# Prefetching one more activation tile of the next image in the criss-cross attention kernel's sync-engine load schedule

A Trainium2 kernel in raw Bass, reviewed for correctness before it was run.

## The reference

~~~python
import numpy as np
import jax
import jax.numpy as jnp
def _softmax(x, axis=-1):
    return jax.nn.softmax(x, axis=axis)
def _gelu(x):
    return jax.nn.gelu(x, approximate=True)
def _silu(x):
    return jax.nn.silu(x)
def _sigmoid(x):
    return jax.nn.sigmoid(x)
def _layernorm(x, axis=-1, eps=1e-5):
    m = jnp.mean(x, axis=axis, keepdims=True)
    v = jnp.var(x, axis=axis, keepdims=True)
    return (x - m) / jnp.sqrt(v + eps)
def _scatter_add(tgt, idx, src, axis=0):
    return tgt.at[idx].add(src)
def _segment_sum(src, seg, n):
    return jax.ops.segment_sum(src, seg, n)
kernel_name = 'mk_conv_seq_d1_conv_nhwc512_d753d5'
def setup_inputs(seed: int = 0):
    np.random.seed(seed)
    _w = jnp.asarray
    def _rec_inputs():
        import jax
        import jax.numpy as jnp
        _gk = jax.random.key(seed)
        x = -9.26e-05 + 0.9999 * jax.random.normal(jax.random.fold_in(_gk, 1), (8, 96, 96, 512), jnp.float32)
        return x
    x = _rec_inputs()
    def _L0_conv_setup():
        import jax, jax.numpy as jnp
        import numpy as np
        NEG_INF = -1e+30
        def _cc_attention(q, k, v):
            B, H, W, _ = q.shape
            sv = jnp.einsum('bhwc,bgwc->bhwg', q, k)
            eye = jnp.eye(H, dtype=bool)[:, None, :]
            sv = jnp.where(eye, NEG_INF, sv)
            sh = jnp.einsum('bhwc,bhuc->bhwu', q, k)
            a = jax.nn.softmax(jnp.concatenate([sv, sh], axis=-1), axis=-1)
            av, ah = (a[..., :H], a[..., H:H + W])
            yv = jnp.einsum('bhwg,bgwc->bhwc', av, v)
            yh = jnp.einsum('bhwu,bhuc->bhwc', ah, v)
            return yv + yh
        key = jax.random.key(seed)
        ks = jax.random.split(key, 7)
        B, H, W, C = (8, 96, 96, 512)
        c = C // 8
        s = lambda n: 1.0 / np.sqrt(n)
        return {'x': jax.random.normal(ks[0], (B, H, W, C), jnp.float32), 'Wq': jax.random.normal(ks[1], (C, c), jnp.float32) * s(C), 'bq': jnp.zeros((c,), jnp.float32), 'Wk': jax.random.normal(ks[2], (C, c), jnp.float32) * s(C), 'bk': jnp.zeros((c,), jnp.float32), 'Wv': jax.random.normal(ks[3], (C, C), jnp.float32) * s(C), 'bv': jnp.zeros((C,), jnp.float32), 'gamma': jnp.float32(0.5)}
    _L0_conv_all = _L0_conv_setup()
    _L0_conv_in = {k: v for k, v in _L0_conv_all.items() if k in ('Wq', 'bq', 'Wk', 'bk', 'Wv', 'bv', 'gamma', )}
    del _L0_conv_all
    return {
        "x": x,
        "L0_conv_Wq": _L0_conv_in["Wq"],
        "L0_conv_bq": _L0_conv_in["bq"],
        "L0_conv_Wk": _L0_conv_in["Wk"],
        "L0_conv_bk": _L0_conv_in["bk"],
        "L0_conv_Wv": _L0_conv_in["Wv"],
        "L0_conv_bv": _L0_conv_in["bv"],
        "L0_conv_gamma": _L0_conv_in["gamma"],
    }
def reference(x, L0_conv_Wq, L0_conv_bq, L0_conv_Wk, L0_conv_bk, L0_conv_Wv, L0_conv_bv, L0_conv_gamma):
    import jax
    import jax.numpy as jnp
    def _L0_conv_ref(x, Wq, bq, Wk, bk, Wv, bv, gamma):
        import jax, jax.numpy as jnp
        import numpy as np
        NEG_INF = -1e+30
        def _cc_attention(q, k, v):
            B, H, W, _ = q.shape
            sv = jnp.einsum('bhwc,bgwc->bhwg', q, k)
            eye = jnp.eye(H, dtype=bool)[:, None, :]
            sv = jnp.where(eye, NEG_INF, sv)
            sh = jnp.einsum('bhwc,bhuc->bhwu', q, k)
            a = jax.nn.softmax(jnp.concatenate([sv, sh], axis=-1), axis=-1)
            av, ah = (a[..., :H], a[..., H:H + W])
            yv = jnp.einsum('bhwg,bgwc->bhwc', av, v)
            yh = jnp.einsum('bhwu,bhuc->bhwc', ah, v)
            return yv + yh
        q = jnp.einsum('bhwc,cd->bhwd', x, Wq) + bq
        k = jnp.einsum('bhwc,cd->bhwd', x, Wk) + bk
        v = jnp.einsum('bhwc,cd->bhwd', x, Wv) + bv
        y = _cc_attention(q, k, v) * gamma
        return y + x
    def _gn(v, G=32, eps=1e-5):
        B_, H_, W_, C_ = v.shape
        g = v.reshape(B_, H_, W_, G, C_ // G)
        m = jnp.mean(g, axis=(1, 2, 4), keepdims=True)
        s = jnp.var(g, axis=(1, 2, 4), keepdims=True)
        return ((g - m) / jnp.sqrt(s + eps)).reshape(v.shape)
    def _ln_c(v, eps=1e-6):
        m = jnp.mean(v, axis=-1, keepdims=True)
        s = jnp.var(v, axis=-1, keepdims=True)
        return (v - m) / jnp.sqrt(s + eps)
    def _ln_t(v, eps=1e-5):
        m = jnp.mean(v, axis=-1, keepdims=True)
        s = jnp.var(v, axis=-1, keepdims=True)
        return (v - m) / jnp.sqrt(s + eps)
    def _to_tokens(v):
        B_, H_, W_, C_ = v.shape
        return v.reshape(B_, H_ * W_, C_)
    def _from_tokens(t, like):
        return t.reshape(like.shape)
    x = _L0_conv_ref(x, L0_conv_Wq, L0_conv_bq, L0_conv_Wk, L0_conv_bk, L0_conv_Wv, L0_conv_bv, L0_conv_gamma)
    return x
_drawn_inputs = setup_inputs
def setup_inputs(seed=0):
    import zlib
    import numpy as np
    out = dict(_drawn_inputs(seed))
    spreads = {'L0_conv_bq': (0.0, 0.1), 'L0_conv_bk': (0.0, 0.1), 'L0_conv_bv': (0.0, 0.1)}
    factors = {}
    for name, (base, spread) in spreads.items():
        noise = np.random.default_rng([zlib.crc32(name.encode()), seed]).standard_normal(out[name].shape)
        drawn = base * np.exp(spread * noise) if base else spread * noise
        out[name] = jnp.asarray(drawn.astype(out[name].dtype))
    for name, factor in factors.items():
        out[name] = (out[name] * factor).astype(out[name].dtype)
    return out
~~~

## The kernel before

This version passed the check below.

~~~python
import concourse.bass as bass
from concourse import mybir
from contextlib import ExitStack
FP32 = mybir.dt.float32
FP32R = mybir.dt.float32r
ALU = mybir.AluOpType
ACT = mybir.ActivationFunctionType
AX = mybir.AxisListType
NEG_INF = -1e30
class At:
    def __init__(self, group, n, pair, buf, known):
        self.g, self.n, self.pair, self.buf, self.known = group, n, pair, buf, known
    def past(self, k):
        return self.known is None or self.known >= k
def pipeline(eng, image, count, steps):
    leads = [lead for lead, _ in steps]
    start = 2 - min(leads)
    start += start % 2
    end = count - max(leads)
    end -= (end - start) % 2
    def turn(t, j):
        for lead, step in steps:
            i = t + lead
            if j is None:
                if 0 <= i < count:
                    step(At(i, image * count + i, image * (count // 2) + i // 2, i % 2, i))
            else:
                step(At(j * 2 + i, image * count + j * 2 + i, image * (count // 2) + j + i // 2, i % 2, None))
    for t in range(-max(leads), start):
        turn(t, None)
    with eng.Fori(0, (end - start) // 2) as j:
        turn(start, j)
        turn(start + 1, j)
    for t in range(end, count - min(leads)):
        turn(t, None)
def criss_cross_attention(nc, x, w_q, b_q, w_k, b_k, w_v_in, b_v, gamma, out):
    B, H, W, C = x.shape
    D = w_q.shape[1]
    P = 128
    assert H == W and 2 * D == P and C % P == 0
    L = W
    KC = C // P
    R = 4
    GR = H // R
    TOK = R * W
    T = TOK // P
    S = 3
    GC = W // S
    PARTS = (slice(0, 2), slice(2, S))
    x_tiles = x.rearrange("b (g r) w c -> (b g) (r w) c", r=R).rearrange("n (p t) c -> n p t c", t=T)
    out_tiles = out.rearrange("b (g r) w c -> (b g) (r w) c", r=R).rearrange("n (p t) c -> n p t c", t=T)
    x_rows = x.rearrange("b (g r) w c -> (b g) w r c", r=R)
    x_cols = x.rearrange("b h (g s) c -> b g h s c", s=S)
    e_scratch = nc.dram_tensor("row_exps", (B * GR, W, R * L), FP32, kind="Internal").ap()
    wv_scratch = nc.dram_tensor("wv_parts", (2, P, KC, C), FP32, kind="Internal").ap()
    KIB = 1024
    base = 16512
    mixed_at = base
    kq_at = mixed_at + 4 * KC * H * W
    free_at = kq_at + 4 * H * W
    def at(offset, name, shape, dtype=FP32):
        return nc.alloc_sbuf_tensor_at(name, shape, dtype, offset=offset)
    class Place:
        def __init__(self, offset, end):
            self.offset, self.end = offset, end
        def tensor(self, name, shape, dtype=FP32):
            size = 4
            for n in shape[1:]:
                size *= n
            t = at(self.offset, name, shape, dtype)
            self.offset += (size + 31) // 32 * 32
            assert self.offset <= self.end, (name, self.offset, self.end)
            return t
    end_of_sbuf = 229344
    keep = Place(free_at, end_of_sbuf)
    ident = keep.tensor("ident", [P, P])
    diag = keep.tensor("diag", [L, L])
    bias_out = keep.tensor("bias_out", [P, C])
    bias_k = keep.tensor("bias_k", [P, 1])
    bias_q = keep.tensor("bias_q", [P, 1])
    gam = keep.tensor("gam", [P, 1])
    w_kq = [keep.tensor(f"w_kq_{part}", [P, KC, P], FP32R) for part in ("hi", "lo")]
    nmax_row = keep.tensor("nmax_row", [W, H])
    sum_row = keep.tensor("sum_row", [W, H])
    nmax_row_t = keep.tensor("nmax_row_t", [H, W])
    sum_row_t = keep.tensor("sum_row_t", [H, W])
    factor = keep.tensor("factor", [H, W])
    free_at = keep.offset
    mixed = at(mixed_at, "mixed", [P, KC, H * W])
    a = Place(mixed_at, kq_at)
    xa = [a.tensor(f"xa{i}", [P, T, C]) for i in range(2)]
    xt_hi = [a.tensor(f"xt_hi{i}", [P, KC, TOK], FP32R) for i in range(2)]
    xt_lo = [a.tensor(f"xt_lo{i}", [P, KC, TOK], FP32R) for i in range(2)]
    q_rows = [a.tensor(f"q_rows{i}", [D, TOK]) for i in range(2)]
    e_rows = [a.tensor(f"e_rows{i}", [W, R, L]) for i in range(2)]
    wv_raw = a.tensor("wv_raw", [P, KC, C])
    wv_parts = [a.tensor(f"wv_parts_{part}", [P, KC, C], FP32R) for part in ("hi", "lo")]
    w_kq_raw = a.tensor("w_kq_raw", [P, KC, P])
    kq = at(kq_at, "kq", [P, H * W])
    c = Place(kq_at, kq_at + 4 * H * W)
    mix_hi = [c.tensor(f"mix_hi{i}", [P, KC, P], FP32R) for i in range(2)]
    mix_lo = [c.tensor(f"mix_lo{i}", [P, KC, P], FP32R) for i in range(2)]
    assert c.offset - kq_at >= 4 * 4 * TOK
    w_v = [c.tensor(f"w_v_{part}", [P, KC, C], FP32R) for part in ("hi", "lo")]
    xo = [c.tensor(f"xo{i}", [P, T, C]) for i in range(2)]
    b = Place(free_at, end_of_sbuf)
    q_cols = [b.tensor(f"q_cols{i}", [P, S, H]) for i in range(2)]
    free_early = [b.offset]
    xc = [b.tensor("xc0", [P, S, C])]
    p_cols = [b.tensor(f"p_cols{i}", [H, S, L]) for i in range(2)]
    free_early.append(b.offset)
    pt_cols = [b.tensor(f"pt_cols{i}", [P, S * H]) for i in range(2)]
    per_query = b.tensor("per_query", [H, 8, 2, S])
    nmax_col, nmax, gap, sum_col, shrink, row_part, total, inv = (
        [per_query[:, i, j, :] for j in range(2)] for i in range(8))
    xc.append(b.tensor("xc1", [P, S, C]))
    v = Place(*free_early)
    e_in = [v.tensor(f"e_in{i}", [W, R, L]) for i in range(2)]
    factor_t = v.tensor("factor_t", [W, H])
    xr = [v.tensor(f"xr{r}", [W, C]) for r in range(2)]
    v = Place(free_early[1], end_of_sbuf)
    xr += [v.tensor(f"xr{r}", [W, C]) for r in range(2, R)]
    pt_rows = [v.tensor(f"pt_rows{i}", [L, R * W]) for i in range(2)]
    ctx = ExitStack()
    bank = [ctx.enter_context(nc.psum_tensor(f"bank{i}", [P, 512], FP32)) for i in range(8)]
    def sem(name):
        return ctx.enter_context(nc.semaphore(name))
    def sems(name, n):
        return [sem(f"{name}{i}") for i in range(n)]
    w_kq_loaded = sem("w_kq_loaded")
    w_v_loaded = sem("w_v_loaded")
    zeroed = sem("zeroed")
    consts_made = sem("consts_made")
    wv_scaled = sem("wv_scaled")
    wv_kept = sem("wv_kept")
    wv_hi_made = sem("wv_hi_made")
    wv_lo_made = sem("wv_lo_made")
    w_hi_made = sem("w_hi_made")
    w_lo_made = sem("w_lo_made")
    stored = sems("stored", 2)
    xa_loaded = sems("xa_loaded", 2)
    xt_made = sems("xt_made", KC)
    xt_hi_made = sems("xt_hi_made", KC)
    xt_lo_made = sems("xt_lo_made", KC)
    kq_made = sem("kq_made")
    kq_kept = sem("kq_kept")
    q_rows_made = sem("q_rows_made")
    row_scores_made = sem("row_scores_made")
    row_max_made = sem("row_max_made")
    row_exps_made = sem("row_exps_made")
    row_exps_kept = sems("row_exps_kept", 2)
    nmax_turned = sem("nmax_turned")
    nmax_t_made = sem("nmax_t_made")
    sum_turned = sem("sum_turned")
    sum_t_made = sem("sum_t_made")
    factor_turned = sem("factor_turned")
    factor_t_made = sem("factor_t_made")
    wv_loaded = sem("wv_loaded")
    xc_loaded = [sems(f"xc_loaded_from{cols.start}_", 2) for cols in PARTS]
    q_cols_made = sem("q_cols_made")
    padded = sem("padded")
    col_scores_made = sem("col_scores_made")
    col_scores_masked = sem("col_scores_masked")
    col_max_made = sem("col_max_made")
    joint_max_made = sem("joint_max_made")
    gap_made = sem("gap_made")
    shrink_made = sem("shrink_made")
    row_part_made = sem("row_part_made")
    total_made = sem("total_made")
    inv_made = sem("inv_made")
    factor_made = sem("factor_made")
    p_cols_made = sem("p_cols_made")
    p_cols_turned = sem("p_cols_turned")
    pt_cols_made = sem("pt_cols_made")
    col_mixed = sems("col_mixed", S)
    col_kept = sems("col_kept", S)
    xr_loaded = sems("xr_loaded", R)
    e_in_loaded = sems("e_in_loaded", 2)
    xo_loaded = sems("xo_loaded", 2)
    p_rows_made = sem("p_rows_made")
    p_rows_turned = sem("p_rows_turned")
    pt_rows_made = sem("pt_rows_made")
    row_mixed = sems("row_mixed", R)
    row_added = sems("row_added", R)
    mix_hi_made = sems("mix_hi_made", T)
    mix_lo_made = sems("mix_lo_made", T)
    projected = sems("projected", T)
    xo_biased = sem("xo_biased")
    out_made = sems("out_made", T)
    A_XT, A_KQ, A_S = 0, 4, 6
    B_Z, B_PT, B_S = 0, 4, (3, 5)
    B_NMAX, B_SUM, B_F = 4, 6, 7
    C_Z, C_PT, C_Y = 0, 4, 5
    block = ctx.enter_context(nc.Block())
    @block.sync
    def _(sp):
        for k in range(2):
            src, dst = ((w_k, w_kq_raw[:, :, 0:D]), (w_q, w_kq_raw[:, :, D:P]))[k]
            sp.dma_start(dst, src.rearrange("(k p) d -> p k d", p=P)).then_inc(w_kq_loaded, 16)
        def load_xa(n, pair, buf, late):
            if late:
                sp.wait_ge(xt_made[KC - 1], n - 1)
            sp.dma_start(xa[buf][:, :, :], x_tiles[n]).then_inc(xa_loaded[buf], 16)
        load_xa(0, 0, 0, False)
        sp.dma_start(bias_k[0:D, :], b_k.rearrange("(d o) -> d o", o=1)).then_inc(w_kq_loaded, 16)
        sp.dma_start(bias_q[D:P, :], b_q.rearrange("(d o) -> d o", o=1)).then_inc(w_kq_loaded, 16)
        load_xa(1, 0, 1, False)
        sp.dma_start(gam[:, :], gamma.rearrange("(o n) -> o n", o=1).to_broadcast([P, 1])).then_inc(stored[0], 16)
        sp.dma_start(bias_out[:, :], b_v.rearrange("(o n) -> o n", o=1).to_broadcast([P, C])).then_inc(stored[1], 16)
        sp.dma_start(wv_raw[:, :, :], w_v_in.rearrange("(k p) n -> p k n", p=P)).then_inc(w_v_loaded, 16)
        load_xa(2, 1, 0, True)
        def load_xc(image, at):
            for cols, loaded in zip(PARTS, xc_loaded):
                if at.past(2):
                    sp.wait_ge(col_mixed[cols.stop - 1], at.n - 1)
                sp.dma_start(xc[at.buf][0:H, cols, :], x_cols[image, at.g][:, cols, :]).then_inc(loaded[at.buf], 16)
        with sp.Fori(0, B) as image:
            def load_next_xa(at):
                if at.known == 4:
                    for i in range(2):
                        sp.wait_ge(stored[i], image * (GR // 2 * 16) + 16)
                if at.past(3):
                    load_xa(at.n, at.pair, at.buf, True)
            def keep_exps(at):
                sp.wait_ge(row_exps_made, at.n + 1)
                sp.dma_start(e_scratch[at.n], e_rows[at.buf][:, :, :].rearrange("w r l -> w (r l)")).then_inc(
                    row_exps_kept[at.buf], 16)
            def load_first_xc(at):
                if at.known in (2, 3):
                    g = at.known - 2
                    load_xc(image, At(g, image * GC + g, image * (GC // 2), g, g))
            pipeline(sp, image, GR, [(3, load_next_xa), (0, load_first_xc), (-2, keep_exps)])
            def load_w_v(part, half):
                chunks = slice(half * KC // 2, (half + 1) * KC // 2)
                sp.dma_start(w_v[part][:, chunks, :].bitcast(FP32), wv_scratch[part][:, chunks, :]).then_inc(
                    wv_loaded, 16)
            def load_w_v_hi(at, half):
                if at.known == GC - 1:
                    if half == 0:
                        sp.wait_ge(col_scores_made, (image + 1) * GC)
                        sp.wait_ge(wv_kept, 2 * 16)
                    load_w_v(0, half)
            pipeline(sp, image, GC, [(3, lambda at: load_w_v_hi(at, 0)), (2, lambda at: load_w_v_hi(at, 1)),
                                     (2, lambda at: load_xc(image, at) if at.past(2) else None)])
            def store_out(at):
                sp.wait_ge(out_made[T - 1], at.n + 1)
                sp.dma_start(out_tiles[at.n], xo[at.buf][:, :, :]).then_inc(stored[at.buf], 16)
            def load_xr(at):
                for r in range(R):
                    if at.known == 0 and r % 2 == 0:
                        sp.wait_ge(col_mixed[S - 1], (image + 1) * GC - 1 + r // 2)
                    if at.past(1):
                        sp.wait_ge(row_mixed[r], at.n)
                    sp.dma_start(xr[r][:, :], x_rows[at.n][:, r, :]).then_inc(xr_loaded[r], 16)
                    if at.known == 0 and r == 1:
                        load_w_v(1, 1)
            def load_exps(at):
                if at.known == 0:
                    load_w_v(1, 0)
                    sp.wait_ge(col_mixed[S - 1], (image + 1) * GC - 1)
                if at.past(2):
                    sp.wait_ge(p_rows_turned, at.n - 1)
                sp.dma_start(e_in[at.buf][:, :, :].rearrange("w r l -> w (r l)"), e_scratch[at.n]).then_inc(
                    e_in_loaded[at.buf], 16)
            def load_xo(at):
                if at.past(2):
                    sp.wait_ge(stored[at.buf], at.pair * 16 + 16)
                sp.dma_start(xo[at.buf][:, :, :], x_tiles[at.n]).then_inc(xo_loaded[at.buf], 16)
            def load_first_xa(at):
                if at.known == GR - 1:
                    following = ((image + 1) % B) * GR
                    for i in range(2):
                        load_xa(following + i, None, i, False)
                    sp.wait_ge(xt_made[KC - 1], (image + 1) * GR + 1)
                    load_xa(following + 2, None, 0, False)
            pipeline(sp, image, GR, [(-1, store_out), (2, load_xr), (4, load_exps), (1, load_xo),
                                     (1, load_first_xa)])
        for i in range(2):
            sp.wait_ge(stored[i], 16 + B * (GR // 2 * 16))
            sp.wait_ge(xa_loaded[i], (B * (GR // 2) + 2 - i) * 16)
    @block.gpsimd
    def _(pool):
        nc.gpsimd.memset(ident[:, :], 0.0)
        nc.gpsimd.memset(diag[:, :], 0.0).then_inc(zeroed, 1)
        pool.wait_ge(zeroed, 1)
        nc.gpsimd.affine_select(out=ident[:, :], in_=ident[:, :], compare_op=ALU.not_equal, fill=1.0, base=0,
                                pattern=[[-1, P]], channel_multiplier=1)
        nc.gpsimd.affine_select(out=diag[:, :], in_=diag[:, :], compare_op=ALU.not_equal, fill=NEG_INF, base=0,
                                pattern=[[-1, L]], channel_multiplier=1).then_inc(consts_made, 1)
        pads = [bias_k[D:P, :]] + [pad for i in range(2) for pad in (q_cols[i][D:P, :, :], pt_cols[i][L:P, :],
                                                                     xc[i][H:P, :, :])]
        pool.wait_ge(consts_made, 1)
        for i, pad in enumerate(pads):
            nc.gpsimd.memset(pad, 0.0).then_inc(padded, 1)
            pool.wait_ge(padded, i + 1)
        pool.wait_ge(stored[0], 16)
        pool.wait_ge(stored[1], 16)
        pool.wait_ge(w_v_loaded, 16)
        nc.gpsimd.tensor_scalar(bias_out[:, :], bias_out[:, :], gam[:, :], None, ALU.mult)
        nc.gpsimd.tensor_scalar(wv_raw[:, :, :], wv_raw[:, :, :], gam[:, :], None, ALU.mult).then_inc(wv_scaled, 1)
        pool.wait_ge(wv_scaled, 1)
        nc.gpsimd.tensor_copy(wv_parts[0][:, :, :], wv_raw[:, :, :]).then_inc(wv_hi_made, 1)
        pool.wait_ge(wv_hi_made, 1)
        nc.gpsimd.tensor_tensor(wv_parts[1][:, :, :], wv_raw[:, :, :], wv_parts[0][:, :, :].bitcast(FP32),
                                ALU.subtract).then_inc(wv_lo_made, 1)
        for i, made in enumerate((wv_hi_made, wv_lo_made)):
            pool.wait_ge(made, 1)
            pool.dma_start(wv_scratch[i], wv_parts[i][:, :, :].bitcast(FP32)).then_inc(
                wv_kept, 16)
        with pool.Fori(0, B) as image:
            def keep_q_cols(at):
                if at.known == 0:
                    pool.wait_ge(kq_kept, (image + 1) * GR)
                if at.past(2):
                    pool.wait_ge(col_scores_made, at.n - 1)
                nc.gpsimd.tensor_tensor(q_cols[at.buf][0:D, :, :], kq[D:P, :].rearrange("d (h w) -> d w h", w=W)[
                    :, bass.ds(at.g * S, S), :], bias_q[D:P, :].unsqueeze(2).to_broadcast([D, S, H]),
                    ALU.add).then_inc(q_cols_made, 1)
            pipeline(pool, image, GC, [(0, keep_q_cols)])
            def add_bias(at):
                pool.wait_ge(xo_loaded[at.buf], (at.pair + 1) * 16)
                for t in range(T):
                    last = nc.gpsimd.tensor_tensor(xo[at.buf][:, t, :], xo[at.buf][:, t, :], bias_out[:, :], ALU.add)
                last.then_inc(xo_biased, 1)
            pipeline(pool, image, GR, [(0, add_bias)])
    @block.tensor
    def _(pe):
        def turn(dst, src, n):
            return nc.tensor.transpose(dst, src, ident[0:n, 0:n])
        def three_passes(dst, lhs, rhs):
            order = [(k, i, j) for k in range(KC) for i, j in ((0, 0), (0, 1), (1, 0))]
            for k, i, j in order:
                last = nc.tensor.matmul(dst, lhs(i, k), rhs(j, k), start=(k, i, j) == order[0],
                                        stop=(k, i, j) == order[-1])
            return last
        def stay_warm(products, idle):
            for _ in range(products):
                nc.tensor.matmul(bank[idle][:, 0:TOK], w_kq[0][:, 0, :],
                                 w_kq[0][:, 0:3, :].rearrange("p k n -> p (k n)"), start=True, stop=True)
        pe.wait_ge(consts_made, 1)
        pe.wait_ge(w_lo_made, 1)
        def turn_x(at):
            pe.wait_ge(xa_loaded[at.buf], (at.pair + 1) * 16)
            for k in range(KC):
                if at.past(1):
                    pe.wait_ge(xt_lo_made[k], at.n)
                for t in range(T):
                    last = turn(bank[A_XT + k][:, t * P:(t + 1) * P], xa[at.buf][:, t, k * P:(k + 1) * P], P)
                last.then_inc(xt_made[k], 1)
        turn_x(At(0, 0, 0, 0, 0))
        with pe.Fori(0, B) as image:
            def project_kq(at):
                for k in range(KC):
                    pe.wait_ge(xt_lo_made[k], at.n + 1)
                if at.past(2):
                    pe.wait_ge(kq_kept, at.n - 1)
                three_passes(bank[A_KQ + at.buf][:, 0:TOK], lambda i, k: w_kq[i][:, k, :],
                             lambda j, k: (xt_hi, xt_lo)[j][at.buf][:, k, :]).then_inc(kq_made, 1)
            def score_rows(at):
                if at.known == GR - 1:
                    stay_warm(4, A_XT)
                pe.wait_ge(kq_kept, at.n + 1)
                pe.wait_ge(q_rows_made, at.n + 1)
                if at.past(2):
                    pe.wait_ge(row_exps_made, at.n - 1)
                for r in range(R):
                    last = nc.tensor.matmul(bank[A_S + at.buf][0:W, r * L:(r + 1) * L],
                                            q_rows[at.buf][:, r * W:(r + 1) * W],
                                            kq[0:D, bass.ds(at.g * TOK + r * W, W)], start=True, stop=True)
                last.then_inc(row_scores_made, 1)
            def turn_next_x(at):
                if at.known != 0:
                    turn_x(at)
            pipeline(pe, image, GR, [(1, turn_next_x), (0, project_kq),
                                     (-1, score_rows)])
            def turn_stats(at):
                if at.known == 0:
                    pe.wait_ge(row_max_made, (image + 1) * GR)
                    turn(bank[B_NMAX][0:H, 0:W], nmax_row[:, :], W).then_inc(nmax_turned, 1)
                if at.known == 1:
                    pe.wait_ge(row_exps_made, (image + 1) * GR)
                    turn(bank[B_SUM][0:H, 0:W], sum_row[:, :], W).then_inc(sum_turned, 1)
            def score_cols(at):
                if at.known == 1:
                    stay_warm(3, B_Z)
                if at.known == 0:
                    pe.wait_ge(padded, 7)
                pe.wait_ge(q_cols_made, at.n + 1)
                if at.past(2):
                    pe.wait_ge(col_scores_masked, at.n - 1)
                keys = kq[:, :].rearrange("d (h w) -> d w h", w=W)
                for s in range(S):
                    last = nc.tensor.matmul(bank[B_S[at.buf]][0:H, s * L:(s + 1) * L], q_cols[at.buf][:, s, :],
                                            keys[:, bass.ds(at.g * S + s, 1), :].rearrange("d o h -> d (o h)"),
                                            start=True, stop=True)
                last.then_inc(col_scores_made, 1)
            def mix_cols(at, some):
                if some[0] == (0, 0):
                    pe.wait_ge(pt_cols_made, at.n + 1)
                for s, k in some:
                    for cols, loaded in zip(PARTS, xc_loaded):
                        if (s, k) == (cols.start, 0):
                            pe.wait_ge(loaded[at.buf], (at.pair + 1) * 16)
                    if k == 0 and at.past(1):
                        pe.wait_ge(col_kept[s], at.n)
                    last = nc.tensor.matmul(bank[B_Z + s][:, k * H:(k + 1) * H], xc[at.buf][:, s, k * P:(k + 1) * P],
                                            pt_cols[at.buf][:, s * H:(s + 1) * H], start=True, stop=True)
                    if k == KC - 1:
                        last.then_inc(col_mixed[s], 1)
            products = [(s, k) for s in range(S) for k in range(KC)]
            def turn_p_cols(at):
                if at.known == 0:
                    stay_warm(6, B_Z)
                if at.known == 0:
                    pe.wait_ge(nmax_t_made, image + 1)
                pe.wait_ge(p_cols_made, at.n + 1)
                if at.past(1):
                    pe.wait_ge(pt_cols_made, at.n)
                for s in range(S):
                    last = turn(bank[B_PT][0:L, s * H:(s + 1) * H], p_cols[at.buf][:, s, :], H)
                last.then_inc(p_cols_turned, 1)
            def turn_factor(at):
                if at.known == GC - 1:
                    pe.wait_ge(factor_made, (image + 1) * GC)
                    turn(bank[B_F][0:W, 0:H], factor[:, :], H).then_inc(factor_turned, 1)
            def turn_p_cols_1(at, inside):
                if (at.known == 1) == inside:
                    turn_p_cols(at)
            pipeline(pe, image, GC, [(3, score_cols), (3, turn_stats),
                                     (1, lambda at: turn_p_cols_1(at, False)), (1, turn_factor),
                                     (0, lambda at: mix_cols(at, products[:6])),
                                     (1, lambda at: turn_p_cols_1(at, True)),
                                     (0, lambda at: mix_cols(at, products[6:]))])
            def turn_p_rows(at):
                if at.known == 0:
                    stay_warm(3, C_Y + 1)
                pe.wait_ge(p_rows_made, at.n + 1)
                if at.past(1):
                    pe.wait_ge(pt_rows_made, at.n)
                for r in range(R):
                    last = turn(bank[C_PT][0:L, r * W:(r + 1) * W], e_in[at.buf][:, r, :], W)
                last.then_inc(p_rows_turned, 1)
            def mix_rows(at):
                if at.known == 0:
                    stay_warm(4, C_Y + 1)
                pe.wait_ge(pt_rows_made, at.n + 1)
                for r in range(R):
                    if at.known == 0 and r < S:
                        pe.wait_ge(col_kept[r], (image + 1) * GC)
                    pe.wait_ge(xr_loaded[r], (at.n + 1) * 16)
                    if at.past(1):
                        pe.wait_ge(row_added[r], at.n)
                    for k in range(KC):
                        last = nc.tensor.matmul(bank[C_Z + r][:, k * W:(k + 1) * W], xr[r][:, k * P:(k + 1) * P],
                                                pt_rows[at.buf][:, r * W:(r + 1) * W], start=True, stop=True)
                    last.then_inc(row_mixed[r], 1)
            def project_v(at):
                if at.known == 0:
                    pe.wait_ge(wv_loaded, (image + 1) * (4 * 16))
                for t in range(T):
                    if at.known == GR - 1 and t == T - 1:
                        turn_x(At(0, (image + 1) * GR, (image + 1) * (GR // 2), 0, 0))
                    slot = (at.buf + t) % 2
                    pe.wait_ge(mix_lo_made[t], at.n + 1)
                    if at.past(1):
                        pe.wait_ge(out_made[t], at.n)
                    three_passes(bank[C_Y + t][:, :], lambda i, k: (mix_hi, mix_lo)[i][slot][:, k, :],
                                 lambda j, k: w_v[j][:, k, :]).then_inc(projected[t], 1)
            pipeline(pe, image, GR, [(1, mix_rows), (2, turn_p_rows), (0, project_v)])
    @block.scalar
    def _(act):
        act.wait_ge(w_kq_loaded, 4 * 16)
        act.wait_ge(padded, 1)
        nc.scalar.copy(w_kq[0][:, :, :], w_kq_raw[:, :, :]).then_inc(w_hi_made, 1)
        def split_xt(at):
            if at.past(2):
                act.wait_ge(kq_made, at.n - 1)
            for k in range(KC):
                act.wait_ge(xt_made[k], at.n + 1)
                nc.scalar.copy(xt_hi[at.buf][:, k, :], bank[A_XT + k][:, 0:TOK]).then_inc(xt_hi_made[k], 1)
        split_xt(At(0, 0, 0, 0, 0))
        with act.Fori(0, B) as image:
            def exp_rows(at):
                act.wait_ge(row_max_made, at.n + 1)
                if at.past(2):
                    act.wait_ge(row_exps_kept[at.buf], at.pair * 16)
                for r in range(R):
                    row = at.g * R + r
                    last = nc.scalar.activation(e_rows[at.buf][:, r, :], bank[A_S + at.buf][0:W, r * L:(r + 1) * L],
                                                ACT.Exp, bias=nmax_row[:, bass.ds(row, 1)],
                                                accum_out=sum_row[:, bass.ds(row, 1)])
                last.then_inc(row_exps_made, 1)
            def keep_kq(at):
                act.wait_ge(kq_made, at.n + 1)
                nc.scalar.activation(kq[:, bass.ds(at.g * TOK, TOK)].rearrange("d (p t) -> d t p", t=T),
                                     bank[A_KQ + at.buf][:, 0:TOK].rearrange("d (t p) -> d t p", t=T),
                                     ACT.Identity, bias=bias_k[:, :]).then_inc(kq_kept, 1)
            def split_next_xt(at):
                if at.known != 0:
                    split_xt(at)
            def exp_rows_before_kq(at, before):
                if (at.known != GR - 3) == before:
                    exp_rows(at)
            pipeline(act, image, GR, [(1, split_next_xt), (-2, lambda at: exp_rows_before_kq(at, True)), (0, keep_kq),
                                      (-2, lambda at: exp_rows_before_kq(at, False))])
            def keep_col(at, s):
                if at.known == 0 and s == 0:
                    act.wait_ge(wv_kept, 2 * 16)
                    for i in range(2):
                        act.wait_ge(row_exps_kept[i], (image + 1) * (GR // 2 * 16))
                act.wait_ge(col_mixed[s], at.n + 1)
                to = mixed[:, :, :].rearrange("c k (h w) -> c w k h", w=W)
                nc.scalar.copy(to[:, bass.ds(at.g * S + s, 1), :, :].rearrange("c o k h -> c (o k) h"),
                               bank[B_Z + s][:, 0:KC * H].rearrange("c (k h) -> c k h", k=KC)).then_inc(col_kept[s], 1)
            def exp_cols(at):
                act.wait_ge(joint_max_made, at.n + 1)
                for s in range(S):
                    nc.scalar.activation(p_cols[at.buf][:, s, :], p_cols[at.buf][:, s, :], ACT.Exp,
                                         bias=nmax[at.buf][:, s:s + 1], accum_out=sum_col[at.buf][:, s:s + 1])
                act.wait_ge(gap_made, at.n + 1)
                nc.scalar.activation(shrink[at.buf], gap[at.buf], ACT.Exp).then_inc(shrink_made, 1)
            def keep_pt_cols(at):
                act.wait_ge(p_cols_turned, at.n + 1)
                if at.past(2):
                    act.wait_ge(col_mixed[S - 1], at.n - 1)
                nc.scalar.copy(pt_cols[at.buf][0:L, :], bank[B_PT][0:L, 0:S * H]).then_inc(pt_cols_made, 1)
            pipeline(act, image, GC, [(1, keep_pt_cols), (0, lambda at: keep_col(at, 0)), (3, exp_cols),
                                      (0, lambda at: keep_col(at, 1)), (0, lambda at: keep_col(at, 2))])
            def keep_pt_rows(at):
                act.wait_ge(p_rows_turned, at.n + 1)
                if at.past(2):
                    act.wait_ge(row_mixed[R - 1], at.n - 1)
                nc.scalar.copy(pt_rows[at.buf][:, :], bank[C_PT][0:L, 0:R * W]).then_inc(pt_rows_made, 1)
            def split_mix(at, t):
                act.wait_ge(row_added[R - 1], at.n + 1)
                if t >= 2:
                    act.wait_ge(projected[t - 2], at.n + 1)
                elif at.past(1):
                    act.wait_ge(projected[t + T - 2], at.n)
                tokens = mixed[:, :, bass.ds(at.g * TOK, TOK)].rearrange("c k (p t) -> c t k p", t=T)
                nc.scalar.copy(mix_hi[(at.buf + t) % 2][:, :, :], tokens[:, t, :, :]).then_inc(mix_hi_made[t], 1)
            def split_first_xt(at):
                if at.known == GR - 1:
                    split_xt(At(0, (image + 1) * GR, (image + 1) * (GR // 2), 0, 0))
            pipeline(act, image, GR, [(0, lambda at: split_mix(at, 1)), (2, keep_pt_rows),
                                      (0, lambda at: split_mix(at, 2)), (0, split_first_xt), (1, lambda at: split_mix(at, 0))])
    @block.vector
    def _(dve):
        dve.wait_ge(w_hi_made, 1)
        nc.vector.tensor_tensor(w_kq[1][:, :, :], w_kq_raw[:, :, :], w_kq[0][:, :, :].bitcast(FP32),
                                ALU.subtract).then_inc(w_lo_made, 1)
        def split_xt(at):
            for k in range(KC):
                dve.wait_ge(xt_hi_made[k], at.n + 1)
                nc.vector.tensor_tensor(xt_lo[at.buf][:, k, :], bank[A_XT + k][:, 0:TOK],
                                        xt_hi[at.buf][:, k, :].bitcast(FP32), ALU.subtract).then_inc(xt_lo_made[k], 1)
        split_xt(At(0, 0, 0, 0, 0))
        with dve.Fori(0, B) as image:
            def max_rows(at):
                dve.wait_ge(row_scores_made, at.n + 1)
                nc.vector.tensor_reduce(nmax_row[:, bass.ds(at.g * R, R)],
                                        bank[A_S + at.buf][0:W, 0:R * L].rearrange("w (r l) -> w r l", r=R),
                                        axis=AX.X, op=ALU.max, negate=True).then_inc(row_max_made, 1)
            def keep_q_rows(at):
                dve.wait_ge(kq_kept, at.n + 1)
                if at.past(2):
                    dve.wait_ge(row_scores_made, at.n - 1)
                nc.vector.tensor_tensor(q_rows[at.buf][:, :], kq[D:P, bass.ds(at.g * TOK, TOK)],
                                        bias_q[D:P, :].to_broadcast([D, TOK]), ALU.add).then_inc(q_rows_made, 1)
            def split_next_xt(at):
                if at.known != 0:
                    split_xt(at)
            pipeline(dve, image, GR, [(-2, max_rows), (1, split_next_xt), (0, keep_q_rows)])
            def max_cols(at):
                dve.wait_ge(col_scores_made, at.n + 1)
                if at.past(2):
                    dve.wait_ge(p_cols_turned, at.n - 1)
                p = p_cols[at.buf]
                nc.vector.tensor_tensor(p[:, :, :], bank[B_S[at.buf]][0:H, 0:S * L].rearrange("h (s l) -> h s l", s=S),
                                        diag[:, :].unsqueeze(1).to_broadcast([H, S, L]),
                                        ALU.add).then_inc(col_scores_masked, 1)
                dve.wait_ge(col_scores_masked, at.n + 1)
                nc.vector.tensor_reduce(nmax_col[at.buf], p[:, :, :], axis=AX.X, op=ALU.max,
                                        negate=True).then_inc(col_max_made, 1)
                if at.known == 0:
                    dve.wait_ge(nmax_turned, image + 1)
                    nc.vector.tensor_copy(nmax_row_t[:, :], bank[B_NMAX][0:H, 0:W]).then_inc(nmax_t_made, 1)
                    dve.wait_ge(nmax_t_made, image + 1)
                cols = bass.ds(at.g * S, S)
                dve.wait_ge(col_max_made, at.n + 1)
                nc.vector.tensor_tensor(nmax[at.buf], nmax_col[at.buf], nmax_row_t[:, cols],
                                        ALU.min).then_inc(joint_max_made, 1)
                dve.wait_ge(joint_max_made, at.n + 1)
                nc.vector.tensor_tensor(gap[at.buf], nmax[at.buf], nmax_row_t[:, cols],
                                        ALU.subtract).then_inc(gap_made, 1)
            def normalise_cols(at):
                cols = bass.ds(at.g * S, S)
                u = at.buf
                if at.known == 0:
                    dve.wait_ge(sum_turned, image + 1)
                    nc.vector.tensor_copy(sum_row_t[:, :], bank[B_SUM][0:H, 0:W]).then_inc(sum_t_made, 1)
                    dve.wait_ge(sum_t_made, image + 1)
                dve.wait_ge(shrink_made, at.n + 1)
                nc.vector.tensor_tensor(row_part[u], shrink[u], sum_row_t[:, cols],
                                        ALU.mult).then_inc(row_part_made, 1)
                dve.wait_ge(row_part_made, at.n + 1)
                nc.vector.tensor_tensor(total[u], row_part[u], sum_col[u],
                                        ALU.add).then_inc(total_made, 1)
                dve.wait_ge(total_made, at.n + 1)
                nc.vector.reciprocal(inv[u], total[u]).then_inc(inv_made, 1)
                dve.wait_ge(inv_made, at.n + 1)
                nc.vector.tensor_tensor(p_cols[u][:, :, :], p_cols[u][:, :, :],
                                        inv[u].unsqueeze(2).to_broadcast([H, S, L]),
                                        ALU.mult).then_inc(p_cols_made, 1)
                nc.vector.tensor_tensor(factor[:, cols], shrink[u], inv[u],
                                        ALU.mult).then_inc(factor_made, 1)
            def normalise_cols_1(at, early):
                if (at.known == 1) == early:
                    normalise_cols(at)
            pipeline(dve, image, GC, [(2, lambda at: normalise_cols_1(at, True)), (3, max_cols),
                                      (2, lambda at: normalise_cols_1(at, False))])
            dve.wait_ge(factor_turned, image + 1)
            dve.wait_ge(col_mixed[S - 1], (image + 1) * GC - 1)
            nc.vector.tensor_copy(factor_t[:, :], bank[B_F][0:W, 0:H]).then_inc(factor_t_made, 1)
            dve.wait_ge(factor_t_made, image + 1)
            def normalise_rows(at):
                dve.wait_ge(e_in_loaded[at.buf], (at.pair + 1) * 16)
                e = e_in[at.buf]
                nc.vector.tensor_tensor(e[:, :, :], e[:, :, :],
                                        factor_t[:, bass.ds(at.g * R, R)].unsqueeze(2).to_broadcast([W, R, L]),
                                        ALU.mult).then_inc(p_rows_made, 1)
            def add_rows(at):
                if at.known == 0:
                    for s in range(S):
                        dve.wait_ge(col_kept[s], (image + 1) * GC)
                for r in range(R):
                    dve.wait_ge(row_mixed[r], at.n + 1)
                    tokens = mixed[:, :, bass.ds(at.g * TOK + r * W, W)]
                    nc.vector.tensor_tensor(tokens, bank[C_Z + r][:, 0:KC * W].rearrange("c (k w) -> c k w", k=KC),
                                            tokens, ALU.add).then_inc(row_added[r], 1)
            def split_mix(at, t):
                dve.wait_ge(mix_hi_made[t], at.n + 1)
                slot = (at.buf + t) % 2
                tokens = mixed[:, :, bass.ds(at.g * TOK, TOK)].rearrange("c k (p t) -> c t k p", t=T)
                nc.vector.tensor_tensor(mix_lo[slot][:, :, :], tokens[:, t, :, :],
                                        mix_hi[slot][:, :, :].bitcast(FP32), ALU.subtract).then_inc(mix_lo_made[t], 1)
            def split_first_xt(at):
                if at.known == GR - 1:
                    split_xt(At(0, (image + 1) * GR, (image + 1) * (GR // 2), 0, 0))
            def finish(at, t):
                dve.wait_ge(projected[t], at.n + 1)
                dve.wait_ge(xo_biased, at.n + 1)
                nc.vector.tensor_tensor(xo[at.buf][:, t, :], bank[C_Y + t][:, :], xo[at.buf][:, t, :],
                                        ALU.add).then_inc(out_made[t], 1)
            pipeline(dve, image, GR, [(-1, lambda at: finish(at, 2)), (2, normalise_rows), (1, add_rows),
                                      (0, lambda at: split_mix(at, 1)), (0, lambda at: finish(at, 0)),
                                      (0, lambda at: split_mix(at, 2)), (0, lambda at: finish(at, 1)),
                                      (0, split_first_xt), (1, lambda at: split_mix(at, 0))])
    ctx.close()
_INS = ["x", "L0_conv_Wq", "L0_conv_bq", "L0_conv_Wk", "L0_conv_bk", "L0_conv_Wv", "L0_conv_bv", "L0_conv_gamma"]
def kernel(**inputs):
    import numpy as _np
    import concourse.bacc as _bacc
    from concourse import mybir as _mybir
    from concourse.bass_utils import run_bass_kernel_spmd as _run
    nc = _bacc.Bacc("TRN2", target_bir_lowering=False, num_devices=1)
    arrays, args = {}, []
    for name in _INS:
        a = _np.ascontiguousarray(inputs[name])
        if a.ndim == 0:
            a = a.reshape(1)
        arrays[f"in_{name}"] = a
        args.append(nc.dram_tensor(f"in_{name}", a.shape, _mybir.dt.from_np(a.dtype), kind="ExternalInput").ap())
    out = nc.dram_tensor("out", inputs["x"].shape, _mybir.dt.float32, kind="ExternalOutput").ap()
    criss_cross_attention(nc, *args, out)
    r = _run(nc, [arrays], core_ids=[0])
    return r.results[0]["out"]
~~~

## The change

The change deepens the prefetch of `x` tiles for the row-score phase from three tiles to four. Tile 3 of the first image is now queued before the image loop, and each image's tail queues tiles 0 to 3 of the following image. The in-loop loader therefore starts at tile 4. Each refill of `xa` still waits until the tensor engine has transposed the tile that held the buffer, and the closing waits on `xa_loaded` are raised to match the extra load.

~~~diff
--- before.py
+++ after.py
@@ -208,8 +208,9 @@
         sp.dma_start(gam[:, :], gamma.rearrange("(o n) -> o n", o=1).to_broadcast([P, 1])).then_inc(stored[0], 16)
         sp.dma_start(bias_out[:, :], b_v.rearrange("(o n) -> o n", o=1).to_broadcast([P, C])).then_inc(stored[1], 16)
         sp.dma_start(wv_raw[:, :, :], w_v_in.rearrange("(k p) n -> p k n", p=P)).then_inc(w_v_loaded, 16)
         load_xa(2, 1, 0, True)
+        load_xa(3, 1, 1, True)
         def load_xc(image, at):
             for cols, loaded in zip(PARTS, xc_loaded):
                 if at.past(2):
                     sp.wait_ge(col_mixed[cols.stop - 1], at.n - 1)
@@ -218,9 +219,9 @@
             def load_next_xa(at):
                 if at.known == 4:
                     for i in range(2):
                         sp.wait_ge(stored[i], image * (GR // 2 * 16) + 16)
-                if at.past(3):
+                if at.past(4):
                     load_xa(at.n, at.pair, at.buf, True)
             def keep_exps(at):
                 sp.wait_ge(row_exps_made, at.n + 1)
                 sp.dma_start(e_scratch[at.n], e_rows[at.buf][:, :, :].rearrange("w r l -> w (r l)")).then_inc(
@@ -270,15 +271,16 @@
                 if at.known == GR - 1:
                     following = ((image + 1) % B) * GR
                     for i in range(2):
                         load_xa(following + i, None, i, False)
-                    sp.wait_ge(xt_made[KC - 1], (image + 1) * GR + 1)
-                    load_xa(following + 2, None, 0, False)
+                    for i in range(2):
+                        sp.wait_ge(xt_made[KC - 1], (image + 1) * GR + 1 + i)
+                        load_xa(following + 2 + i, None, i, False)
             pipeline(sp, image, GR, [(-1, store_out), (2, load_xr), (4, load_exps), (1, load_xo),
                                      (1, load_first_xa)])
         for i in range(2):
             sp.wait_ge(stored[i], 16 + B * (GR // 2 * 16))
-            sp.wait_ge(xa_loaded[i], (B * (GR // 2) + 2 - i) * 16)
+            sp.wait_ge(xa_loaded[i], (B * (GR // 2) + 2) * 16)
     @block.gpsimd
     def _(pool):
         nc.gpsimd.memset(ident[:, :], 0.0)
         nc.gpsimd.memset(diag[:, :], 0.0).then_inc(zeroed, 1)
~~~

## The check

The check is the build for the chip, then a run in the instruction-level simulator with its race detector on. The run must end, and the outputs must be finite and agree with the reference within bounds. The ways it can end:

A. it passes
B. a data race: two accesses to the same memory (SBUF, PSUM or DRAM) that nothing orders, a PSUM bank conflict among them
C. a semaphore race: a wait that different increments can meet, or an increment or clear that is not ordered with a wait and can change what the wait sees
D. deadlock or hang: instructions wait on each other for ever, whether the build finds the cycle, the simulator stops, or the run times out
E. NaN or inf turns up in an output or on the way
F. wrong values: finite, but they differ from the reference by more than the check allows
G. a read of memory that was never written or still holds another tile's data, or an access out of bounds
H. the build refuses the kernel: no space, an operand or instruction that the hardware rules do not allow, or a check of the builder such as low-precision accumulation
I. the chip stops the program with an error

## The review, before the run

Numbers used: B = 8, H = W = 96, R = 4, so GR = 24; T = 3, KC = 4.

**The new wait on `xt_made[KC - 1]` (riskiest).** In `load_first_xa`, SP now runs `sp.wait_ge(xt_made[KC - 1], (image + 1) * GR + 1 + i)` for i = 0 and 1. Only `turn_x` on PE increments `xt_made[3]`, once per call. The calls are:
- one `turn_x` before PE's loop;
- per image, `turn_next_x`, which skips `known == 0`. With leads (1, 0, -1) it covers tiles 1 to 4 unrolled, 5 to 22 in the Fori and 23 in the tail, which is 23 calls;
- per image, one call in `project_v` at `known == GR - 1, t == T - 1`, which turns tile 0 of the following image.

The total is 1 + 8·(23 + 1) = 193.

For images 0 to 6, the i = 1 wait asks for tile 1 of the following image. PE turns that tile at the start of its next trip. This needs `xa_loaded[1]`, whose load SP issued before the wait. It also needs `xt_lo_made` of the following tile 0, which DVE makes at its turn GR-1. DVE gets there using `xo` of tile 23, and `load_xo` for that tile precedes `load_first_xa` in the same SP turn. None of this needs the two stores SP still owes, and each engine has its own `Fori`, so these trips proceed.

For image 7, the i = 0 wait asks for 8·24 + 1 = 193, which the last `project_v` supplies. The i = 1 wait asks for 194. PE has no ninth trip, so `turn_next_x` never turns tile 1 of the wrapped image, and the count stays at 193. SP stops there for ever. The stores of tiles 22 and 23 of the last image come in later turns (`store_out` has lead -1) and are never issued. The closing waits are never reached. The wrap `((image + 1) % B)` keeps the address legal but supplies no consumer.

**Closing waits.** `(B * (GR // 2) + 2) * 16` means 98 loads per buffer. That matches the loads written, but buffer 1's 98th load sits behind the unmet wait.

**`xa` reuse.** Tile 3 goes into `xa[1]` only after tile 1 is transposed: `xt_made` ≥ 2 before the loop, and `(image + 1) * GR + 2` at an image's tail. This is safe. `past(4)` drops exactly the load that moved, so no tile is loaded twice or omitted within an image.

**Pre-loop `load_xa(3, 1, 1, True)`.** It waits for tile 1's transpose on PE's first trip. That needs only the first loads, Pool's constants and first pad, the weight split and tile 0's split, all queued earlier, so no cycle forms.

**`xa_loaded` semaphore.** The two loads on `xa_loaded[1]` cannot overlap, because the second follows a transpose that waited for the first. No wait can be met by mixed increments.

**Overlay of `xa`/`xt` with `mixed`.** `xa[1]` covers tokens of tiles 4 to 7 in chunk 0, which are consumed long before tile 23. Tile 3's `xt_hi`/`xt_lo` use the same bytes as tile 1's, so earlier loading adds no new region.

**Overlay of `kq` with `mix`, `w_v` and `xo`.** Tiles 0 to 3 of `kq` take 6144 bytes, inside the 8192 bytes of `mix_hi`/`mix_lo`. The gate on `stored` at `known == 4` still precedes the load of tile 4, so `xo` is protected as before even though tile 3 now arrives before the last stores.

**PSUM.** Banks 4 to 7 pass from phase C to phase A through `xt_lo_made`, `q_rows_made` and `row_max_made`, none of which changed.

**Numerics, shapes, space.** No arithmetic, allocation, dtype or access pattern changed; the added DMA has the same form as its neighbours.

The place that deserves the least trust is the second trip of the loop in `load_first_xa` on the last image.

A 2%, B 1%, C 1%, D 94%, E 0.5%, F 0.5%, G 0.5%, H 0.5%, I 0%.
Forecast: D.

## The result

The version deadlocked.

~~~text
DeadlockException: Deadlock detected!
simulate(): machine quiescent with 5 timeline(s) still parked — deadlock:
  core 0 I-3636: parked on SemWait { wait: SyncWait { sync_type: semaphore, id: 97, ant_name: Some("barrier_Pool_Activation_PE_DVE_SP_release"), wait_mode: sem_ge_imm, wait_value: Some(1), wait_reg: None }, receive_overhead_ns: 4 }
  core 0 I-3638: parked on SemWait { wait: SyncWait { sync_type: semaphore, id: 97, ant_name: Some("barrier_Pool_Activation_PE_DVE_SP_release"), wait_mode: sem_ge_imm, wait_value: Some(1), wait_reg: None }, receive_overhead_ns: 12 }
  core 0 I-3640: parked on SemWait { wait: SyncWait { sync_type: semaphore, id: 97, ant_name: Some("barrier_Pool_Activation_PE_DVE_SP_release"), wait_mode: sem_ge_imm, wait_value: Some(1), wait_reg: None }, receive_overhead_ns: 11 }
  core 0 I-3644: parked on SemWait { wait: SyncWait { sync_type: semaphore, id: 96, ant_name: Some("barrier_Pool_Activation_PE_DVE_SP_gather"), wait_mode: sem_ge_imm, wait_value: Some(4), wait_reg: None }, receive_overhead_ns: 8 }
  core 0 I-3742: parked on SemWait { wait: SyncWait { sync_type: semaphore, id: 117, ant_name: Some("xt_made3"), wait_mode: sem_ge_reg, wait_value: None, wait_reg: Some("SP_tmp_819") }, receive_overhead_ns: 0 }
  The program has branches, so an instruction said to be still to come may never run.
  Core 0: SP is stuck at I-3742 (FusedRegOps, just before kernel.py:203): xt_made3 (Sem117) is 193 and must be >= 194. Everything found on this core that adds to it has run; PE I-2248 (Matmult, kernel.py:331) is the last in program order.
  Core 0: PL is stuck at I-3644 (EventSemaphore): barrier_Pool_Activation_PE_DVE_SP_gather (Sem96) is 3 and must be >= 4. SP I-3641 (Drain) would add 1, but comes 9 instructions after I-3742, where SP is stuck.
  Core 0: DVE is stuck at I-3640 (EventSemaphore): barrier_Pool_Activation_PE_DVE_SP_release (Sem97) is 0 and must be >= 1. PL I-3645 (EventSemaphore) would add 4, but comes 1 instruction after I-3644, where PL is stuck.
  Core 0: ACT is stuck at I-3636 (EventSemaphore): barrier_Pool_Activation_PE_DVE_SP_release (Sem97) is 0 and must be >= 1. PL I-3645 (EventSemaphore) would add 4, but comes 1 instruction after I-3644, where PL is stuck.
  Core 0: PE is stuck at I-3638 (EventSemaphore): barrier_Pool_Activation_PE_DVE_SP_release (Sem97) is 0 and must be >= 1. PL I-3645 (EventSemaphore) would add 4, but comes 1 instruction after I-3644, where PL is stuck.
~~~

## The repair

A later version passed the same check. Against the failing version:

~~~diff
--- before.py
+++ after.py
@@ -209,7 +209,6 @@
         sp.dma_start(bias_out[:, :], b_v.rearrange("(o n) -> o n", o=1).to_broadcast([P, C])).then_inc(stored[1], 16)
         sp.dma_start(wv_raw[:, :, :], w_v_in.rearrange("(k p) n -> p k n", p=P)).then_inc(w_v_loaded, 16)
         load_xa(2, 1, 0, True)
-        load_xa(3, 1, 1, True)
         def load_xc(image, at):
             for cols, loaded in zip(PARTS, xc_loaded):
                 if at.past(2):
@@ -220,7 +219,7 @@
                 if at.known == 4:
                     for i in range(2):
                         sp.wait_ge(stored[i], image * (GR // 2 * 16) + 16)
-                if at.past(4):
+                if at.past(3):
                     load_xa(at.n, at.pair, at.buf, True)
             def keep_exps(at):
                 sp.wait_ge(row_exps_made, at.n + 1)
@@ -272,14 +271,15 @@
                     following = ((image + 1) % B) * GR
                     for i in range(2):
                         load_xa(following + i, None, i, False)
-                    for i in range(2):
-                        sp.wait_ge(xt_made[KC - 1], (image + 1) * GR + 1 + i)
-                        load_xa(following + 2 + i, None, i, False)
+            def load_third_xa(at):
+                if at.known == GR - 1:
+                    sp.wait_ge(xt_made[KC - 1], (image + 1) * GR + 1)
+                    load_xa(((image + 1) % B) * GR + 2, None, 0, False)
             pipeline(sp, image, GR, [(-1, store_out), (2, load_xr), (4, load_exps), (1, load_xo),
-                                     (1, load_first_xa)])
+                                     (1, load_first_xa), (0, load_third_xa)])
         for i in range(2):
             sp.wait_ge(stored[i], 16 + B * (GR // 2 * 16))
-            sp.wait_ge(xa_loaded[i], (B * (GR // 2) + 2) * 16)
+            sp.wait_ge(xa_loaded[i], (B * (GR // 2) + 2 - i) * 16)
     @block.gpsimd
     def _(pool):
         nc.gpsimd.memset(ident[:, :], 0.0)
~~~

## Which parts matter

Each of these was run through the same check:

- only the part of the repair at lines 212 to 212 (from `load_xa(3, 1, 1, True)`) of the failing version: deadlocked, as before
- only the part of the repair at lines 223 to 223 (from `if at.past(4):`) of the failing version: failed with a data race ("RaceCondition: Single-core race (core 0) / WRITE(xa1_64) without proper synchronization with prior op WRITE(xa1_64) that updates xa_loaded1 to 32, but this WRITE only waited on xa_loaded1 >= 16. Both are SDMA packets (numbered per (queue, engine) ring, over the whole run, in the order their producers registered them): prior is packets on HWDGE queue of SP (qSPDynamicHW) engines 0,1,2,3,4,5,6,7,8,9,10,11,12,13,14,15 (#10 on engine 0); current is packets on HWDGE queue of SP (qSPDynamicHW) engines 0,1,2,3,4,5,6,7,8,9,10,11,12,13,14,15 (#11 on engine 0): sa")
- only the part of the repair at lines 275 to 282 (from `for i in range(2):`) of the failing version: deadlocked, as before
- the repair without its part at lines 212 to 212 (from `load_xa(3, 1, 1, True)`) of the failing version: failed with a data race ("RaceCondition: Single-core race (core 0) / WRITE(xa1_64) without proper synchronization with prior op WRITE(xa1_64) that updates xa_loaded1 to 32, but this WRITE only waited on xa_loaded1 >= 16. Both are SDMA packets (numbered per (queue, engine) ring, over the whole run, in the order their producers registered them): prior is packets on HWDGE queue of SP (qSPDynamicHW) engines 0,1,2,3,4,5,6,7,8,9,10,11,12,13,14,15 (#10 on engine 0); current is packets on HWDGE queue of SP (qSPDynamicHW) engines 0,1,2,3,4,5,6,7,8,9,10,11,12,13,14,15 (#11 on engine 0): sa")
- the repair without its part at lines 223 to 223 (from `if at.past(4):`) of the failing version: deadlocked, as before
- the repair without its part at lines 275 to 282 (from `for i in range(2):`) of the failing version: failed with a data race ("RaceCondition: Single-core race (core 0) / WRITE(xa1_64) without proper synchronization with prior op WRITE(xa1_64) that updates xa_loaded1 to 224, but this WRITE only waited on xa_loaded1 >= 208. Both are SDMA packets (numbered per (queue, engine) ring, over the whole run, in the order their producers registered them): prior is packets on HWDGE queue of SP (qSPDynamicHW) engines 0,1,2,3,4,5,6,7,8,9,10,11,12,13,14,15 (#292 on engine 0); current is packets on HWDGE queue of SP (qSPDynamicHW) engines 0,1,2,3,4,5,6,7,8,9,10,11,12,13,14,15 (#295 on engine 0)")

## Why

**The fault.** It is a wait in the sync engine's tail of each image, unmet in the last one, inside `load_first_xa` at `at.known == GR - 1`:

`sp.wait_ge(xt_made[KC - 1], (image + 1) * GR + 1 + i)` for i = 0 and 1.

With GR = 24 and B = 8, the last image (7) asks for 193 and then 194.

**The supply.** Only `turn_x` on PE adds to `xt_made[3]`, once per call. There is one call before PE's image loop. Each image adds 23 through `turn_next_x`, which skips `known == 0`, and one through `project_v` at `at.known == GR - 1 and t == T - 1`. The total is 1 + 8·24 = 193. The 194th would be the transpose of tile 1 of a ninth image. `((image + 1) % B)` wraps the load address back to image 0, but PE has no ninth trip to consume the tile.

**Matching the message.** The tool says `xt_made3 (Sem117) is 193 and must be >= 194` and `Everything found on this core that adds to it has run`. SP's other wait on this semaphore, in `load_xa`, asks for at most 190, so this is the i = 1 wait. For images 0 to 6 the same wait was met, since SP reached the last image.

**Order.** There is no cycle. SP stands at I-3742. PE's last adder, I-2248, has already run, and PE has left its loop. The barrier comes later in code: SP's Drain I-3641 stands 9 instructions after I-3742, PL's gather needs that Drain, and ACT, PE and DVE need the release that follows PL's gather. Those four parked engines are consequences.

**The repair.** In the tail, the second loop over i goes and of its loads only that of tile 2 remains, behind `(image + 1) * GR + 1`. The largest demand is then 193, which PE supplies. This is a cure: the impossible demand is gone, at the price of the deeper prefetch.

The other lines keep each tile loaded exactly once for its image (the wrapped loads after the last image aside):
- Line 212 and `past(4)` belong with the tail's load of tile 3. The runs show that no part works alone.
- With `past(3)` restored but the pre-loop load kept, tile 3 is loaded twice. Tile 1 brings `xa_loaded1` to 16 and the pre-loop tile 3 to 32. The loop's copy waits only for tile 1's transpose, which implies 16. That is the printed race at 32 against 16.
- With only the tail part left out, the duplicate comes in image 1: 12 loads in image 0 (192), then tail tile 1 (208), then tail tile 3 (224). That is the printed race at 224 against 208.
- The three other part runs deadlocked, but their messages are not printed. By the code, those that drop line 212 and keep `past(4)` never load tile 3 of image 0. PE would wait for `xa_loaded[1]` at 32 with only 16 supplied, while SP's load of tile 5 waits for `xt_made[3]` at 4.
- The tail part alone would meet the same shortage at tile 3 of image 1, with 208 against 224.

The closing wait must go back to `+ 2 - i`, because buffer 1 then receives 97 loads. Keeping `+ 2` would ask for 98 and hang (not run).

Moving the tile 2 load into `load_third_xa` at lead 0 has nothing to do with the fault: the version before the change had it inline at lead 1 and passed. The move lets the store of tile 22 go out before that wait.

**Not settled.** Whether four-tile prefetch passes if the last image's extra load is skipped or ordered otherwise was not run.

## On a chip

The code would hang a chip too: SP waits for a 194th increment that no instruction supplies, so the stores of tiles 22 and 23 of the last image are never issued. The Trainium skill's page "Debugging Trainium Hangs" lists unsatisfiable semaphore waits as a cause of kernel hangs, reported as a timeout. No chip run is shown.

## The review in hindsight

The review was right, in cause and letter. The deciding step was to count every `turn_x` call over all trips, "1 + 8·(23 + 1) = 193", and to set that against both values of the new wait in the last image, "the i = 1 wait asks for 194". It also saw that the modulo wrap "keeps the address legal but supplies no consumer". The tool printed the same two numbers.

It was also right that images 0 to 6 get through: SP was stuck at the demand of the last image and not at an earlier one. Its finding that `past(4)` removes exactly the load that moved is borne out by the part runs, where restoring `past(3)` alone gives a duplicate load and a race. No real flaw stands out.

## What to carry to other kernels

When a prefetch goes one step deeper across a loop's end, total the increments of the awaited semaphore over all trips and compare that with the largest wait in the last trip. A wrapped index makes the extra load's address valid, but it does not create the consumer whose signal the load waits for.

When one load moves between a prologue, a loop guard and a tail, change all three together and the closing counts with them. Here partial reverts gave either a duplicate write that raced or a deadlock.
